# A change to a kernel

A Trainium2 kernel in raw Bass. Each change is traced through the code before it is run; then its result is given, and at the end why.

## The inputs

The reference program's inputs, by name, type and shape:

~~~text
L0_attn_x: float32 [4, 512, 512]
L0_attn_Wq: float32 [512, 16, 32]
L0_attn_bq: float32 [16, 32]
L0_attn_Wk: float32 [512, 16, 1]
L0_attn_bk: float32 [16, 1]
L0_attn_Wv: float32 [512, 16, 1]
L0_attn_bv: float32 [16, 1]
L0_ffn_weight: float32 [512, 512]
L0_ffn_bias: float32 [512]
L0_ffn_centroids: float32 [64, 512]
L0_ffn_assignments: int32 [512]
L0_c: float32 [4, 512]
L0_wmod: float32 [512, 3072]
L1_attn_w_q: float32 [512, 4096]
L1_attn_w_k: float32 [512, 1024]
L1_attn_w_v: float32 [512, 1024]
L1_attn_w_o: float32 [4096, 512]
L1_ffn_gate_wq: int32 [1792, 512]
L1_ffn_gate_scale: float32 [1792]
L1_ffn_up_wq: int32 [1792, 512]
L1_ffn_up_scale: float32 [1792]
L1_ffn_down_wq: int32 [512, 1792]
L1_ffn_down_scale: float32 [512]
L1_c: float32 [4, 512]
L1_wmod: float32 [512, 3072]
~~~

## The kernel

This version passes the check below. Parts that the changes do not touch are left out, as marked.

~~~python
from contextlib import ExitStack
import concourse.bass as bass
from concourse import mybir
ALU = mybir.AluOpType
ACT = mybir.ActivationFunctionType
AX = mybir.AxisListType
F32 = mybir.dt.float32
F32R = mybir.dt.float32r
BF16 = mybir.dt.bfloat16
I32 = mybir.dt.int32
P = 128
EPS = 1e-5
# ... lines 13 to 17 left out
def adaln_two_blocks(nc, x, Wq, bq, Wk, bk, Wv, bv, ffn_w, ffn_b, cent, assign, c0, wmod0,
                     w_q, w_k, w_v, w_o, gate_wq, gate_s, up_wq, up_s, down_wq, down_s, c1, wmod1, out):
    B, S, D = x.shape
    DC = D // P
    TB = S // P
    NT = B * TB
# ... lines 24 to 26 left out
    HD = P
    NQ = w_q.shape[1] // HD
    NKV = w_k.shape[1] // HD
    GQ = NQ // NKV
    F = gate_wq.shape[0]
    FC = F // P
    QSCALE = float(HD) ** -0.5
    PAIR = 2
    assert D == 512 and S == 512 and E0 * H0 == D and GQ * HD == D and F % P == 0
    x_t = x.rearrange("b (t p) d -> b p t d", p=P)
    out_t = out.rearrange("b (t p) d -> b p t d", p=P)
    mid = nc.dram_tensor("x_mid", [B, S, D], F32, kind="Internal").ap()
    mid_t = mid.rearrange("b (t p) d -> b p t d", p=P)
    att = nc.dram_tensor("attended", [B, S, D], F32, kind="Internal").ap()
    att_t = att.rearrange("b (t p) d -> b p t d", p=P)
    ctx = ExitStack()
    with ctx:
        names = [0]
        def sb(stack, name, shape, dt):
            names[0] += 1
            return stack.enter_context(nc.sbuf_tensor(f"{name}_{names[0]}", shape, dt))
        def sem(name):
            names[0] += 1
            return ctx.enter_context(nc.semaphore(f"{name}_{names[0]}"))
        ps = ctx.enter_context(nc.psum_tensor("ps", [P, 8, 512], F32))
        ident = sb(ctx, "ident", [P, P], F32)
        ident_b = sb(ctx, "ident_b", [P, P], BF16)
        mod = [sb(ctx, f"mod{layer}", [P, NM, B], F32) for layer in range(2)]
        mv_2 = sb(ctx, "mv_2", [P, NT, 2], F32)
        rstd_2 = sb(ctx, "rstd_2", [P, NT], F32)
        def gate_rows(pe, bank, layer, which, b):
            for c in range(DC):
                col = mod[layer][:, DC * which + c, b:b + 1].to_broadcast([P, P])
                last = nc.tensor.transpose(ps[:, bank, c * P:(c + 1) * P], col, ident[:])
            return last
        def mod_rows(bank, layer, wm, cT, column):
            for k in range(DC):
                last = nc.tensor.matmul(ps[0:B, bank, :], cT[:, layer, k, :], wm[:, k, column:column + D],
                                        start=(k == 0), stop=(k == DC - 1))
            return last
        def mods_finish(link, layer, turned_mods, first, end, tmp):
            m = mod[layer]
# ... lines 69 to 79 left out
        def tile_stats(link, xt, stats, mv):
            for t in range(TB):
                last = nc.vector.bn_stats(stats[:, t, :], xt[:, t, :])
# ... lines 83 to 87 left out
        def normalise(link, xt, mv, std, xh):
            link(nc.vector.reciprocal(std[:], std[:]))
            for t in range(TB):
                last = nc.vector.tensor_scalar(xh[:, t, :], xt[:, t, :], mv[:, t, 0:1], std[:, t:t + 1],
                                               ALU.subtract, ALU.mult)
            return last
        def turn_chunk(bank, xh, c):
            for t in range(TB):
                last = nc.tensor.transpose(ps[:, bank, t * P:(t + 1) * P], xh[:, t, c * P:(c + 1) * P], ident[:])
            return last
        def modulate(dst, bank, layer, scale, shift, c, b):
# ... lines 99 to 111 stand in the diff
            sp.dma_start(wk_in[:], wk_v[:, :, bass.ts(g, HD)]).then_inc(kv_in, 16)
            sp.dma_start(wv_in[:], wv_v[:, :, bass.ts(g, HD)]).then_inc(kv_in, 16)
        l0 = ExitStack()
        with l0:
            X = sb(l0, "X", [P, NT, D], F32)
            w_in = sb(l0, "w_in", [P, DC, D], F32)
            cen_in = sb(l0, "cen_in", [NCL, D], F32)
            bias_r = sb(l0, "bias_r", [P, D], F32)
            asg = sb(l0, "asg", [NCL, D], I32)
            ld_ffn = sem("ld_ffn")
            a = ExitStack()
            with a:
                wm0 = sb(a, "wm0", [P, DC, 6 * D], F32)
                wm1_b = sb(a, "wm1_b", [P, DC, 2 * D], F32)
# ... lines 126 to 132 stand in the diff
                bcat = sb(a, "bcat", [P, 3 * E0], F32)
                stats = sb(a, "stats", [P, TB, 6], F32)
                mv = sb(a, "mv", [P, TB, 2], F32)
                std = sb(a, "std", [P, TB], F32)
                xh = sb(a, "xh", [P, TB, D], F32)
                hT = sb(a, "hT", [P, DC, S], F32)
# ... lines 139 to 143 left out
                ld_c, ld_w, ld_b = (sem(n) for n in ("ld_c", "ld_w", "ld_b"))
                ld_wm = [sem(f"ld_wm{k}") for k in range(6)]
                ld_x = [sem(f"ld_x{b}") for b in range(B)]
                consts, silu_done, ct_turned, ct_copied = (sem(n) for n in ("consts", "silu", "ct_turned", "ct_copied"))
                rows_full, rows_copied, mods_ps, mods_done, chain = (sem(n) for n in (
                    "rows_full", "rows_copied", "mods_ps", "mods_done", "chain"))
                mrow = sb(a, "mrow", [B, 2, D], F32)
                var_done, std_done, xh_done, turned, hT_done = (sem(n) for n in ("var", "std", "xh", "turned", "hT"))
                projected, logits, ex_done, upd_done, wcat_done = (sem(n) for n in ("projected", "logits", "ex", "upd", "wcat"))
                gates_ps, x1_done = sem("gates_ps"), sem("x1")
                BANK_R, BANK_T, BANK_P, BANK_G = 0, 2, 6, 7
                turned_mods = [ps[:, BANK_P, TB * 3 * E0 + k * NM * B:TB * 3 * E0 + (k + 1) * NM * B] for k in range(2)]
                at_c = TB * 3 * E0 + 2 * NM * B
                turned_c = ps[:, BANK_P, at_c:at_c + 2 * DC * B]
                MODS = [(layer, v) for layer in range(2) for v in range(6)]
                MODS_BEHIND = {0: range(3, 5), 1: range(5, 7), 2: range(7, 10), 3: range(10, 12)}
                with nc.Block() as block:
                    @block.sync
                    def _(sp):
                        for layer, c in enumerate((c0, c1)):
                            sp.dma_start(c_in[:, layer, :], c).then_inc(ld_c, 16)
                        sp.dma_start(X[:, 0:TB, :], x_t[0]).then_inc(ld_x[0], 16)
# ... lines 166 to 175 left out
                        for b in range(1, B):
                            if b < 3:
                                load_wm(wm0[:, :, 2 * D * b:2 * D * (b + 1)], wmod0, b, ld_wm[b])
                            sp.dma_start(X[:, b * TB:(b + 1) * TB, :], x_t[b]).then_inc(ld_x[b], 16)
# ... lines 180 to 194 left out
                        pool.wait_ge(consts, 2)
                        nc.gpsimd.tensor_copy(ident_b[:], ident[:]).then_inc(consts, 1)
                        for b in range(B):
                            Xb = X[:, b * TB:(b + 1) * TB, :]
                            pool.wait_ge(upd_done, b + 1)
                            nc.gpsimd.tensor_tensor(Xb, Xb, upd[:], ALU.add).then_inc(x1_done, 1)
# ... lines 201 to 207 stand in the diff
                            act.wait_ge(var_done, b + 1)
                            nc.scalar.activation(std[:], mv[:, :, 1], ACT.Sqrt).then_inc(std_done, 1)
                        def transposed(b):
                            if b == 0:
                                act.wait_ge(mods_done, 1)
                            else:
# ... lines 214 to 217 left out
                        def copy_rows(m):
# ... lines 219 to 221 left out
                            nc.scalar.activation(mrow[:, m % 2, :], ps[0:B, BANK_R + m % 2, :], ACT.Copy).then_inc(rows_copied, 1)
# ... lines 223 to 236 left out
                    def _(dve):
# ... lines 238 to 242 left out
                        def statistics(b):
                            dve.wait_ge(ld_x[b], 16)
# ... lines 245 to 247 left out
                        def normal(b):
# ... lines 249 to 251 left out
                            normalise(link, X[:, b * TB:(b + 1) * TB, :], mv, std, xh).then_inc(xh_done, 1)
# ... lines 253 to 302 left out
                        mods_finish(link, 0, turned_mods[0], MOD_SB, 6, tmp_g)
                        mods_finish(link, 1, turned_mods[1], 0, 6, tmp_g)
                    @block.tensor
                    def _(pe):
                        pe.wait_ge(consts, 2)
                        pe.wait_ge(silu_done, 1)
# ... lines 309 to 315 stand in the diff
                            pe.wait_ge(xh_done, b + 1)
                            for c in range(DC):
                                if b >= 1:
                                    pe.wait_ge(hT_done, DC * (b - 1) + c + 1)
                                turn_chunk(BANK_T + c, xh, c).then_inc(turned, 1)
                        def make_rows(m):
                            layer, which = MODS[m]
# ... lines 323 to 325 left out
                            wm, first = (wm0, 0) if layer == 0 else (wm1_a, 0) if which < 4 else (wm1_b, 4)
                            mod_rows(BANK_R + m % 2, layer, wm, cT, D * (which - first)).then_inc(rows_full, 1)
                        def turn_rows(m):
                            layer, which = MODS[m]
                            pe.wait_ge(rows_copied, m + 1)
                            for c in range(DC):
                                k = (which * DC + c) * B
                                last = nc.tensor.transpose(turned_mods[layer][:, k:k + B], mrow[:, m % 2, c * P:(c + 1) * P],
# ... lines 334 to 364 left out
            f = ExitStack()
            with f:
# ... lines 367 to 372 left out
                xh = sb(f, "xh", [P, TB, D], F32)
                hT = sb(f, "hT", [P, DC, S], F32)
                hP = [sb(f, f"hP{i}", [P, 2, DC, S], F32R) for i in range(2)]
# ... lines 376 to 386 left out
                clid = sb(f, "clid", [NCL, 1], I32)
# ... lines 388 to 395 left out
                names_ = ("chain", "var", "std", "xh", "turned", "hT", "hi", "lo", "cen_ps", "cenT", "w_ps", "wf", "w_hi",
                          "w_lo", "lgps", "lg", "ex", "iota", "zeroed", "bias_hi", "bias", "top_done", "top_ps", "selb", "rsel_ps",
                          "rsel", "gate_ps", "gsel", "dense", "drained", "u_done", "x2", "stored",
                          "var_2", "std_2", "rstd_2", "xh_2", "turned_2", "hf_2", "hi_2", "lo_2")
                s = {n: sem("f_" + n) for n in names_}
                BANK_L, BANK_X = 0, 1
                BANK_T, BANK_D = 2, 6
                hf2 = [hT[:], xh[:]]
                with nc.Block() as block:
                    @block.sync
                    def _(sp):
                        for t in range(NT):
                            sp.wait_ge(s["x2"], t + 1)
                            sp.dma_start(mid_t[t // TB][:, t % TB, :], X[:, t, :]).then_inc(s["stored"], 16)
                        sp.wait_ge(s["stored"], 16 * NT)
# ... lines 411 to 426 left out
                    def _(act):
                        def root(b):
                            act.wait_ge(s["var"], b + 1)
                            nc.scalar.activation(std[:], mv[:, :, 1], ACT.Sqrt).then_inc(s["std"], 1)
                        def transposed(b):
                            if b >= 1:
                                act.wait_ge(s["lgps"], b)
                                act.wait_ge(s["lo"], DC * b)
# ... lines 435 to 440 left out
                        def drain(t):
# ... lines 442 to 444 left out
                            nc.scalar.activation(dense[:, t, :], ps[:, BANK_D + t % 2, :], ACT.Copy).then_inc(s["drained"], 1)
                        act.wait_ge(s["cen_ps"], 1)
                        nc.scalar.activation(cenT[:], ps[:, BANK_X, 0:DC * NCL].rearrange("p (c k) -> p c k", c=DC),
                                             ACT.Copy).then_inc(s["cenT"], 1)
                        for c in range(DC):
                            act.wait_ge(s["w_ps"], c + 1)
                            nc.scalar.activation(wf[:, c, :], ps[:, BANK_T + c, :], ACT.Copy).then_inc(s["wf"], 1)
                            nc.scalar.activation(wT[0][:, c, :], ps[:, BANK_T + c, :], ACT.Copy).then_inc(s["w_hi"], 1)
                            if c == 1:
                                root(0)
                        nc.scalar.activation(bias_hi[:], bias_r[0:ROW_LO + 1, :], ACT.Copy).then_inc(s["bias_hi"], 1)
                        act.wait_ge(s["zeroed"], 1)
                        nc.scalar.activation(bias_p[0:1, :], bias_r[0:1, :], ACT.Copy).then_inc(s["bias"], 1)
# ... lines 458 to 468 left out
                        nc.scalar.activation(rsel[:], ps[:, BANK_L, :], ACT.Copy).then_inc(s["rsel"], 1)
                        for i in range(PAIR):
                            tiles = slice(TB * i, TB * (i + 1))
                            act.wait_ge(s["var_2"], i + 1)
                            nc.scalar.activation(rstd_2[:, tiles], mv_2[:, tiles, 1], ACT.Sqrt).then_inc(s["std_2"], 1)
                            act.wait_ge(s["rstd_2"], i + 1)
                            for t in range(TB * i, TB * (i + 1)):
                                last = nc.scalar.activation(xh[:, t % TB, :], X[:, t, :], ACT.Identity, bias=shift[:, t:t + 1],
                                                            scale=rstd_2[:, t:t + 1])
                            last.then_inc(s["xh_2"], 1)
                            for c in range(DC):
# ... lines 480 to 483 left out
                                modulate(hA[0][:, c, i * S:(i + 1) * S], BANK_T + c, 1, MOD_CA, MOD_SA, c, i).then_inc(s["hi_2"], 1)
                        tiles = slice(TB * PAIR, NT)
                        act.wait_ge(s["var_2"], PAIR + 1)
                        nc.scalar.activation(rstd_2[:, tiles], mv_2[:, tiles, 1], ACT.Sqrt).then_inc(s["std_2"], 1)
                    @block.vector
                    def _(dve):
# ... lines 490 to 496 left out
                        def normal(b):
# ... lines 498 to 500 left out
                            normalise(link, X[:, b * TB:(b + 1) * TB, :], mv, std, xh).then_inc(s["xh"], 1)
# ... lines 502 to 511 left out
                        for b in range(B):
                            for c in range(DC):
                                dve.wait_ge(s["hi"], DC * b + c + 1)
                                nc.vector.tensor_tensor(hP[1][:, b % 2, c, :], hT[:, c, :], hP[0][:, b % 2, c, :].bitcast(F32),
                                                        ALU.subtract).then_inc(s["lo"], 1)
                            if b + 1 < B:
                                dve.wait_ge(s["xh"], b + 1)
# ... lines 519 to 560 left out
                        def inverse_2(i):
                            tiles = slice(TB * i, TB * (i + 1))
                            dve.wait_ge(s["std_2"], i + 1)
                            link(nc.vector.reciprocal(rstd_2[:, tiles], rstd_2[:, tiles]))
                            nc.vector.scalar_tensor_tensor(shift[:, tiles], mv_2[:, tiles, 0], -1.0, rstd_2[:, tiles],
                                                           ALU.mult, ALU.mult).then_inc(s["rstd_2"], 1)
                        def lows_2(i):
                            for c in range(DC):
                                dve.wait_ge(s["hi_2"], DC * i + c + 1)
                                nc.vector.tensor_tensor(hA[1][:, c, i * S:(i + 1) * S], hT[:, c, :],
                                                        hA[0][:, c, i * S:(i + 1) * S].bitcast(F32), ALU.subtract) \
# ... lines 572 to 589 left out
                        link(nc.vector.reciprocal(rstd_2[:, TB * PAIR:], rstd_2[:, TB * PAIR:]))
                    @block.tensor
                    def _(pe):
# ... lines 593 to 601 left out
                        def turn(b):
                            pe.wait_ge(s["xh"], b + 1)
                            for c in range(DC):
# ... lines 605 to 608 left out
                                turn_chunk(BANK_T + c, xh, c).then_inc(s["turned"], 1)
                        def linear(t):
# ... lines 611 to 616 left out
                            if r == 0:
                                pe.wait_ge(s["lo"], DC * (b + 1))
# ... lines 619 to 654 left out
                        for i in range(PAIR):
                            pe.wait_ge(s["xh_2"], i + 1)
                            for c in range(DC):
                                if i >= 1:
                                    pe.wait_ge(s["hi_2"], c + 1)
                                turn_chunk(BANK_T + c, xh, c).then_inc(s["turned_2"], 1)
        a = ExitStack()
        with a:
            NP = PAIR * TB
# ... lines 664 to 672 left out
            JOBS = ["V0", "K0", "Q0", "K1", "Q1", "V1"] + [f"Q{u}" for u in range(2, UNITS)] + \
                   [f"W{t}" for t in range(NP)]
            NJ = len(JOBS)
# ... lines 676 to 687 left out
            acc = sb(a, "acc", [P, NP, D], F32)
            wq_v = w_q.rearrange("(c p) n -> p c n", p=P)
            wo_v = w_o.rearrange("(g h p) n -> g p h n", p=P, h=GQ)
            wo_ld = sem("wo_ld")
            qkv_split, wo_split = sem("qkv_split"), sem("wo_split")
# ... lines 693 to 695 left out
            waits_seen = sem("waits_seen")
# ... lines 697 to 710 left out
            at = ExitStack()
            with at:
                with ExitStack() as early:
                    rows_1 = sb(early, "rows_1", [P, TB, D], F32)
                    hf = sb(early, "hf", [P, PAIR, DC, S], F32)
                kT = [sb(at, f"kT{i}", [P, PAIR, S], F32R) for i in range(2)]
                oT = [sb(at, f"oT{i}", [P, PAIR, GQ, S], F32R) for i in range(2)]
                vT = sb(at, "vT", [P, S], F32)
                V = [sb(at, f"V{i}", [P, PAIR, TB - 1, HD], F32R) for i in range(2)]
                qT = [sb(at, f"qT{i}", [P, 2, S - P], F32R) for i in range(2)]
# ... lines 721 to 729 left out
                job_full = sem("job_full")
                job_hi, kq_ready, v_copied = (sem(n) for n in ("job_hi", "kq_ready", "v_copied"))
                s_full, max_done, exp_done, rinv_done, p_ready = (sem(n) for n in (
                    "s_full", "max_done", "exp_done", "rinv_done", "p_ready"))
                t_full, t_hi, t_ready = (sem(n) for n in ("t_full", "t_hi", "t_ready"))
                o_full, o_hi, o_ready = (sem(n) for n in ("o_full", "o_hi", "o_ready"))
                w_hi, acc_done, cleared = (sem(n) for n in ("w_hi", "acc_done", "cleared"))
                gate_r = sb(at, "gate_r", [P, B, D], F32)
                mask = sb(at, "mask", [P, TB * P], F32)
                masked = sem("masked")
                gates_full, gates_copied, gated = (sem(n) for n in ("gates_full", "gates_copied", "gated"))
                n_xh, n_turned, n_hf, n_hi, n_lo = (sem("n_" + n) for n in ("xh", "turned", "hf", "hi", "lo"))
                ld_x = [sem(f"ld_x{i}") for i in range(PAIR)]
                stored = [sem(f"stored{t}") for t in range(NP)]
# ... lines 744 to 752 left out
                def full(g, name):
                    return NJ * g + (JOB[name] + 2)
# ... lines 755 to 758 left out
                def left(g, j):
                    name = JOBS[j]
                    if j < 0:
                        return acc_done, NP * g + (NP + j + 1)
                    if name[0] == "W":
                        return acc_done, NP * g + (NP + int(name[1:]) + 1)
# ... lines 765 to 767 left out
                with nc.Block() as block:
                    @block.sync
                    def _(sp):
                        for pair in range(B // PAIR):
                            if pair == 0:
                                load_q(sp, 0)
                            with sp.Fori(NKV * pair, NKV * (pair + 1)) as g:
                                sp.wait_ge(wo_split, GQ * g + GQ)
                                sp.dma_start(wo_in[:], wo_v[bass.ds(g % NKV, 1)].rearrange("g p h n -> p (g h) n")).then_inc(wo_ld, 16)
                                sp.wait_ge(qkv_split, NSPL * g + NSPL)
                                load_kv(sp, (g + 1) % NKV)
                                load_q(sp, (g + 1) % NKV)
                            for t in range(NP):
                                sp.wait_ge(gated, NP * pair + t + 1)
                                sp.dma_start(att_t[PAIR * pair + t // TB][:, t % TB, :], acc[:, t, :]).then_inc(stored[t], 16)
                        for t in range(NP):
                            sp.wait_ge(stored[t], 16 * (B // PAIR))
                    @block.gpsimd
                    def _(pool):
# ... lines 787 to 796 left out
                        for t in range(NP):
                            nc.gpsimd.memset(acc[:, t, :], 0.0).then_inc(cleared, 1)
                        pool.wait_ge(cleared, NP)
                        pool.sem_inc(wo_split, GQ)
                        for pair in range(B // PAIR):
                            with pool.Fori(NKV * pair, NKV * (pair + 1)) as g:
                                pool.wait_ge(wo_ld, 16 * g + 16)
                                pool.wait_ge(job_full, NJ * g + 1)
# ... lines 805 to 812 left out
                                split_qkv(pool, w_hi, HIS * g + HIS, lambda n: pool.wait_ge(job_full, full(g, last_use[n])))
                            for t in range(NP):
                                pool.wait_ge(acc_done, NP * NKV * (pair + 1) + t + 1)
# ... lines 816 to 818 left out
                            if pair + 1 < B // PAIR:
                                for t in range(NP):
                                    pool.wait_ge(stored[t], 16 * (pair + 1))
                                    nc.gpsimd.memset(acc[:, t, :], 0.0).then_inc(cleared, 1)
                    @block.tensor
                    def _(pe):
                        pe.sem_inc(job_full, 1)
                        for b in range(B):
                            gate_rows(pe, BANK_G[b], 1, MOD_GA, b).then_inc(gates_full, 1)
                        for pair in range(B // PAIR):
                            heads = NKV * pair
                            if pair >= 1:
# ... lines 831 to 833 left out
                                for i in range(PAIR):
                                    pe.wait_ge(n_xh, PAIR * (pair - 1) + i + 1)
                                    if i == 1:
                                        pe.wait_ge(acc_done, NP * heads + NP)
# ... lines 838 to 844 left out
                            with pe.Fori(NKV * pair, NKV * (pair + 1)) as g:
# ... lines 846 to 849 left out
                                def project(name, w, cols, b):
                                    bank = job_bank(name)
                                    for c in range(DC):
                                        for n, (i, k) in enumerate(((0, 0), (0, 1), (1, 0))):
                                            last = nc.tensor.matmul(ps[:, bank, :], w[i][:, c, cols],
                                                                    hT[k][:, c, b * S:(b + 1) * S],
                                                                    start=(c == 0 and n == 0), stop=(c == DC - 1 and n == 2))
                                    last.then_inc(job_full, 1)
# ... lines 858 to 909 left out
                                def out_project(t):
# ... lines 911 to 920 left out
                                    last.then_inc(job_full, 1)
# ... lines 922 to 955 left out
                                for t in range(TB, NP):
                                    out_project(t)
                    @block.scalar
                    def _(act):
                        def load_rows(pair):
                            nc.scalar.dma_start(probs_flat, mid_t[PAIR * pair]).then_inc(ld_x[0], 16)
                            nc.scalar.dma_start(rows_1[:], mid_t[PAIR * pair + 1]).then_inc(ld_x[1], 16)
                        act.sem_inc(exp_done, TB)
                        for b in range(B):
                            act.wait_ge(gates_full, b + 1)
                            nc.scalar.activation(gate_r[:, b, :], ps[:, BANK_G[b], :], ACT.Copy).then_inc(gates_copied, 1)
                        for pair in range(B // PAIR):
                            if pair >= 1:
                                act.wait_ge(t_full, NTJ * NKV * pair)
# ... lines 970 to 974 left out
                            with act.Fori(NKV * pair, NKV * (pair + 1)) as g:
                                def hi(name, dst, first, scale=1.0):
                                    j = JOB[name]
                                    act.wait_ge(job_full, full(g, JOBS[j]))
                                    bank = ps[:, BANK_J + j % 2, :]
                                    nc.scalar.activation(first, bank[:, 0:P], ACT.Copy, scale=scale)
                                    nc.scalar.activation(dst, bank[:, S - dst.shape[-1]:], ACT.Copy, scale=scale).then_inc(job_hi, 1)
                                def v_copy(b):
                                    j = JOB[f"V{b}"]
                                    act.wait_ge(job_full, full(g, JOBS[j]))
                                    nc.scalar.activation(vT[:], ps[:, BANK_J + j % 2, :], ACT.Copy).then_inc(v_copied, 1)
# ... lines 986 to 992 left out
                                def turned_hi(name, dst, col, single=None, single_col=0):
                                    act.wait_ge(t_full, turned(g, name))
                                    bank = ps[:, BANK_T + TJOB[name] % 2, :]
                                    if single is not None:
                                        nc.scalar.activation(single, bank[:, single_col:single_col + P], ACT.Copy)
                                    nc.scalar.activation(dst, bank[:, col:col + dst.shape[-1]], ACT.Copy).then_inc(t_hi, 1)
# ... lines 999 to 1016 left out
                                for u in range(UNITS):
                                    if u + 1 < UNITS:
                                        exps(u + 1)
                                    t_part(u, 0)
                                    t_part(u, 1)
                                    if u in STEP_Q:
                                        hi_q(STEP_Q[u])
                                    t_part(u, 2)
                                    act.wait_ge(o_full, UNITS * g + (u + 1))
# ... lines 1026 to 1031 stand in the diff
                        dve.sem_inc(o_ready, 1)
                        dve.sem_inc(acc_done, NP)
                        dve.wait_ge(masked, 2)
                        for pair in range(B // PAIR):
                            for i in range(PAIR if pair >= 1 else 0):
                                dve.wait_ge(ld_x[i], 16 * pair)
                                for t in range(TB):
                                    n = (PAIR * pair + i) * TB + t
                                    last = nc.vector.tensor_scalar(rows(i, t), rows(i, t), mv_2[:, n, 0:1], rstd_2[:, n:n + 1],
                                                                   ALU.subtract, ALU.mult)
                                last.then_inc(n_xh, 1)
                            for i in range(PAIR if pair >= 1 else 0):
                                for c in range(DC + 1):
                                    n = DC * (PAIR * (pair - 1) + i) + c
                                    if c < DC:
                                        dve.wait_ge(n_hf, n + 1)
                                        nc.vector.tensor_copy(hT[0][:, c, i * S:(i + 1) * S], hf[:, i, c, :]).then_inc(n_hi, 1)
                                    if c >= 1:
                                        dve.wait_ge(n_hi, n)
                                        nc.vector.tensor_tensor(hT[1][:, c - 1, i * S:(i + 1) * S], hf[:, i, c - 1, :],
                                                                hT[0][:, c - 1, i * S:(i + 1) * S].bitcast(F32),
                                                                ALU.subtract).then_inc(n_lo, 1)
                            with dve.Fori(NKV * pair, NKV * (pair + 1)) as g:
                                def lo(name, dst, hi_part, done, scale=1.0):
                                    j = JOB[name]
                                    dve.wait_ge(job_hi, NKQ * g + (KQ_JOBS.index(name) + 1))
                                    nc.vector.scalar_tensor_tensor(dst, ps[:, BANK_J + j % 2, S - dst.shape[-1]:], scale, hi_part.bitcast(F32),
                                                                   ALU.mult, ALU.subtract).then_inc(done, 1)
                                def lo_kq(name, dst, hi_part, scale=1.0):
                                    lo(name, dst, hi_part, kq_ready, scale)
# ... lines 1062 to 1089 left out
                                def add_out(t):
                                    j = JOB[f"W{t}"]
                                    dve.wait_ge(job_full, full(g, JOBS[j]))
# ... lines 1093 to 1116 left out
                                    nc.vector.tensor_tensor(oT[1][:, u // GQ, u % GQ, :], ps[:, BANK_V, :],
                                                            oT[0][:, u // GQ, u % GQ, :].bitcast(F32), ALU.subtract) \
                                        .then_inc(o_ready, 1)
                                    if u == 0:
                                        v_part(1)
                                for t in range(TB, NP):
                                    add_out(t)
# ... lines 1124 to 1194 stand in the diff
                    with sp.Fori(1, B) as n:
                        nxt = (n + 1) % B
                        sp.wait_ge(s["st"], 16 * TB * n)
                        sp.dma_start(xt[:, bass.ds((n + 1) % 2, 1)].rearrange("p k t d -> p (k t) d"),
                                     mid_t[bass.ds(nxt, 1)].rearrange("b p t d -> p (b t) d")).then_inc(s["ld_x"], 16)
                        for t in range(TB):
                            sp.wait_ge(s["x3"], TB * n + (TB + t - 1))
                            sp.dma_start(at[:, t % 2, :], att_t[bass.ds(nxt, 1), :, t, :].rearrange("b p d -> p (b d)")) \
                                .then_inc(ld_at[t % 2], 16)
                        for t in range(TB):
                            sp.wait_ge(s["y"], TB * n + (t + 1))
                            sp.dma_start(out_t[bass.ds(n, 1), :, t, :].rearrange("b p d -> p (b d)"),
                                         xt[:, bass.ds(n % 2, 1), t, :].rearrange("p k d -> p (k d)")).then_inc(s["st"], 16)
                    sp.wait_ge(s["st"], 16 * TB * B)
                @block.gpsimd
                def _(pool):
                    def add_attention(n, slot):
                        for t in range(TB):
                            pool.wait_ge(s["ld_x"], 16 * n + 32)
                            pool.wait_ge(ld_at[t % 2], 32 * n + 16 * (t // 2 + 1))
                            pool.sem_inc(waits_seen, 1)
                            x_ = xt[:, slot, t, :].rearrange("p k d -> p (k d)")
                            nc.gpsimd.tensor_tensor(x_, x_, at[:, t % 2, :], ALU.add).then_inc(s["x3"], 1)
                    add_attention(0, slice(1, 2))
                    with pool.Fori(1, B) as n:
                        add_attention(n, bass.ds((n + 1) % 2, 1))
# ... lines 1221 to 1230 stand in the diff
                    def modulated(r, b):
                        for c in range(DC):
                            act.wait_ge(s["turned"], DC * r + (c + 1))
                            act.wait_ge(s["lo"], DC * r + (c + 1))
                            bias = mod[1][:, DC * MOD_SB + c, bass.ds(b, 1)]
                            scale = mod[1][:, DC * MOD_CB + c, bass.ds(b, 1)]
# ... lines 1237 to 1239 left out
                    def batch(n, first):
                        for j in range(FC):
                            act.wait_ge(s["gate"], FC * n + (j + 1))
                            act.wait_ge(s["hid"], FC * n + (j + 1))
                            nc.scalar.activation(sg[:, j % 2, :], ps[:, 2 * (j % 2), :], ACT.Silu,
                                                 scale=gsc[:, j:j + 1]).then_inc(s["sg"], 1)
                            if first and j + AHEAD < FC:
                                for q in range(3 * (j + AHEAD), 3 * (j + AHEAD) + 3):
                                    cast(q)
                            act.wait_ge(s["hid"], FC * n + (j + 3))
                            nc.scalar.activation(hd[0][:, j, :], hid[:, j % 2, :], ACT.Copy).then_inc(s["hhi"], 1)
                            if j == J_ROOT:
# ... lines 1252 to 1259 stand in the diff
                    modulated(0, 0)
                    batch(0, True)
                    with act.Fori(1, B) as n:
                        batch(n, False)
                @block.vector
                def _(dve):
                    def statistics(r, tile, t):
                        dve.wait_ge(s["x3"], TB * r + (t + 1))
                        nc.vector.bn_stats(stats[:, t, :], tile).then_inc(s["stat"], 1)
                    def variances(r):
# ... lines 1270 to 1276 left out
                    def normal(r, tiles, dst):
# ... lines 1278 to 1280 left out
                        for t in range(TB):
                            nc.vector.tensor_scalar(dst[:, t, :], tiles(t), mv[:, t, 0:1], std[:, t:t + 1],
                                                    ALU.subtract, ALU.mult).then_inc(s["xh"], 1)
                    def lows(r):
                        for c in range(DC):
                            dve.wait_ge(s["hi"], DC * r + (DC + c + 1))
                            nc.vector.tensor_tensor(hT[1][:, c, :], hf[:, c % 2, :], hT[0][:, c, :].bitcast(F32),
                                                    ALU.subtract).then_inc(s["lo"], 1)
                    def prepare(q):
                        j = q // 3
                        dve.wait_ge(s["w_turned"], q + 1)
                        bank = ps[:, BANK_W + q % 3, 0:D // 2].bitcast(BF16)
                        if q % 3 < 2:
                            nc.vector.tensor_copy((gw, uw)[q % 3][:, :, j * P:(j + 1) * P],
                                                  bank.rearrange("p (c o) -> p c o", c=DC)).then_inc(s["prepped"], 1)
                        else:
                            nc.vector.tensor_copy(dw[:, j, :], bank).then_inc(s["prepped"], 1)
                    def batch(n, first, here, other):
                        for j in range(FC):
                            q = FC * n + j
                            dve.wait_ge(s["up"], q + 1)
                            dve.wait_ge(s["sg"], q + 1)
                            dve.wait_ge(s["hlo"], q + 1)
                            nc.vector.scalar_tensor_tensor(hid[:, j % 2, :], ps[:, 2 * (j % 2) + 1, :], usc[:, j:j + 1],
                                                           sg[:, j % 2, :], ALU.mult, ALU.mult).then_inc(s["hid"], 1)
                            if first and j + AHEAD < FC:
                                for w in range(3 * (j + AHEAD), 3 * (j + AHEAD) + 3):
                                    prepare(w)
                            dve.wait_ge(s["hhi"], q + 1)
                            nc.vector.tensor_tensor(hd[1][:, j, :], hid[:, j % 2, :], hd[0][:, j, :].bitcast(F32),
                                                    ALU.subtract).then_inc(s["hlo"], 1)
# ... lines 1312 to 1315 left out
                        normal(n + 1, other, xh)
                        for t in range(TB):
                            q = TB * n + t
                            dve.wait_ge(s["down"], q + 1)
                            gate = dgb[:, bass.ds(n, 1), :].rearrange("p b d -> p (b d)")
                            nc.vector.tensor_tensor(yt[:, t % 2, :], gate, ps[:, t, :], ALU.mult).then_inc(s["yt"], 1)
                            dve.wait_ge(s["yt"], q + 1)
                            nc.vector.tensor_tensor(here(t), here(t), yt[:, t % 2, :], ALU.add).then_inc(s["y"], 1)
                            if t == 0:
                                lows(n + 1)
                    dve.sem_inc(s["hid"], 2)
                    dve.sem_inc(s["lo"], 2)
                    dve.sem_inc(s["hlo"], 1)
                    dve.wait_ge(s["ld_x"], 16)
                    dve.wait_ge(ld_at_first, 16)
                    for t in range(TB + 1):
                        if t < TB:
                            nc.vector.tensor_tensor(xt[:, 0, t, :], xt[:, 0, t, :], at_first[:, t, :], ALU.add).then_inc(s["x3"], 1)
                        if t >= 1:
                            statistics(0, xt[:, 0, t - 1, :], t - 1)
# ... lines 1336 to 1338 left out
                    normal(0, lambda t: xt[:, 0, t, :], xt[:, 1])
# ... lines 1340 to 1342 left out
                    dve.wait_ge(s["ld_dsc"], 16)
                    for b in range(B):
                        dve.wait_ge(s["gates"], b + 1)
                        nc.vector.tensor_tensor(dgb[:, b, :], dsc[:], ps[:, b, :], ALU.mult).then_inc(s["dgb"], 1)
                    dve.wait_ge(ld_s, 32)
                    batch(0, True, lambda t: xt[:, 0, t, :], lambda t: xt[:, 1, t, :])
                    with dve.Fori(1, B) as n:
                        def tile(k):
                            return lambda t: xt[:, bass.ds((n + k) % 2, 1), t, :].rearrange("p k d -> p (k d)")
                        batch(n, False, tile(0), tile(1))
                @block.tensor
                def _(pe):
                    def turn(r, src):
                        pe.wait_ge(s["xh"], TB * r + TB)
# ... lines 1357 to 1359 left out
                    def turn_weights(q):
                        pe.wait_ge(s["cast"], q + 1)
                        if q >= 3:
                            pe.wait_ge(s["prepped"], q - 2)
                        bank = ps[:, BANK_W + q % 3, 0:D // 2].bitcast(BF16)
                        for c in range(DC):
                            last = nc.tensor.transpose(bank[:, c * P:(c + 1) * P], wb[:, q % WB, c * P:(c + 1) * P], ident_b[:])
                        last.then_inc(s["w_turned"], 1)
                    def down(n, t):
                        pe.wait_ge(s["hlo"], FC * n + FC)
                        for j in range(FC):
                            if j == FC - 1:
                                pe.wait_ge(s["hlo"], FC * n + (FC + 1))
                            for h in range(2):
                                last = nc.tensor.matmul(ps[:, t, :], hd[h][:, j, t * P:(t + 1) * P], dw[:, j, :],
                                                        start=(j == 0 and h == 0), stop=(j == FC - 1 and h == 1))
                        last.then_inc(s["down"], 1)
                    def batch(n, first):
                        for j in range(FC):
                            if j == 0:
                                pe.wait_ge(s["lo"], DC * n + (DC + 2))
                            if first:
                                pe.wait_ge(s["prepped"], 3 * j + 3)
                                if j < 2:
                                    pe.wait_ge(s["dgb"], 2 * j + 2)
                            elif j < 2:
                                pe.wait_ge(s["y"], TB * n + (2 * j + 2 - TB))
                            pe.wait_ge(s["hid"], FC * n + (j + 1))
                            for w, bank, done in ((gw, 2 * (j % 2), "gate"), (uw, 2 * (j % 2) + 1, "up")):
# ... lines 1389 to 1393 left out
                            if first and j + AHEAD < FC:
                                for q in range(3 * (j + AHEAD), 3 * (j + AHEAD) + 3):
                                    turn_weights(q)
                        down(n, 0)
                        if first:
                            pe.wait_ge(s["prepped"], NW)
                        turn(n + 1, xh)
                        for t in range(1, TB):
                            down(n, t)
                    for b in range(B):
                        gate_rows(pe, b, 1, MOD_GB, b).then_inc(s["gates"], 1)
                    for q in range(3):
                        turn_weights(q)
                    pe.wait_ge(s["prepped"], 3)
                    turn(0, xt[:, 1])
# ... lines 1409 to 1434 left out
~~~

## The check

Each version is built for the chip and then run in the instruction-level simulator with its race detector on. The run must end, and the outputs must be finite and agree with the reference within bounds. A version can fail by a data race, a semaphore race, a deadlock, NaN or inf, wrong values, a read of memory that it has not written, or a refusal by the build. The simulator fills memory that was never written with NaN and refuses most reads of bytes that still belong to an earlier tile. The race detector takes semaphore waits and drains, with what follows from them, as order. Queue order serves between TensorE's matmuls and transposes, except in the row-tile case below; on another engine it does not order a compute instruction's write after an earlier compute instruction's read, whatever the distance. It also counts as data races, when nothing orders them, two engines on one PSUM bank and 32-partition quadrant, reads included; two matmuls from different row tiles of one tiling mode into one bank and quadrant; and two Pool instructions in which different Q7 cores both read or both write the same 16 partitions, the cores being counted from each operand's start partition. A wait on an engine's compute instruction covers its earlier compute instructions. Most reads of SBUF or PSUM bytes last written under another tensor's name are refused, padding included.

## Change 1, to the kernel above

~~~diff
--- before.py
+++ after.py
@@ -99,13 +99,34 @@
             return nc.scalar.activation(dst, ps[:, bank, :], ACT.Identity,
                                         bias=mod[layer][:, DC * shift + c, b:b + 1],
                                         scale=mod[layer][:, DC * scale + c, b:b + 1])
+        WB = 4
+        wb = sb(ctx, "wb", [P, WB, D], BF16)
         with ExitStack() as early:
             wm1_a = sb(early, "wm1_a", [P, DC, 4 * D], F32)
+        with ExitStack() as late:
+            xt = sb(late, "xt", [P, 2, TB, D], F32)
+            xh_m = sb(late, "xh_m", [P, TB, D], F32)
+            at_first = sb(late, "at_first", [P, TB, D], F32)
+        raw = xh_m[:].bitcast(I32)
         second = ctx.enter_context(ExitStack())
         hA = [sb(second, f"hA{i}", [P, DC, PAIR * S], F32R) for i in range(2)]
         wk_in = sb(second, "wk_in", [P, DC, HD], F32)
         wv_in = sb(second, "wv_in", [P, DC, HD], F32)
         kv_in, q_in = sem("kv_in"), sem("q_in")
+        ld_raw = [sem(f"ld_raw{k}") for k in range(WB)]
+        ld_xm, ld_at_first, cast_done = sem("ld_xm"), sem("ld_at_first"), sem("cast_done")
+        g_v = gate_wq.rearrange("(j p) i -> j p i", p=P)
+        u_v = up_wq.rearrange("(j p) i -> j p i", p=P)
+        d_v = down_wq.rearrange("(o p) (j i) -> j p o i", p=P, i=P)
+        def load_weights(dma, q):
+            j, slot = q // 3, q % WB
+            if q % 3 < 2:
+                dma(raw[:, slot, :], (g_v, u_v)[q % 3][j]).then_inc(ld_raw[slot], 16)
+            else:
+                dma(raw[:, slot, :].rearrange("p (o i) -> p o i", i=P), d_v[j]).then_inc(ld_raw[slot], 16)
+        def cast_weights(act, q):
+            act.wait_ge(ld_raw[q % WB], 16 * (q // WB + 1))
+            nc.scalar.activation(wb[:, q % WB, :], raw[:, q % WB, :], ACT.Copy).then_inc(cast_done, 1)
         wk_v = w_k.rearrange("(c p) n -> p c n", p=P)
         wv_v = w_v.rearrange("(c p) n -> p c n", p=P)
         def load_kv(sp, g):
@@ -126,7 +147,6 @@
                 cT = sb(a, "cT", [P, 2, DC, B], F32)
                 tmp_g = sb(a, "tmp_g", [P, 2, DC, B], F32)
                 c_in = sb(a, "c_in", [B, 2, D], F32)
-                c_act = sb(a, "c_act", [B, 2, D], F32)
                 wq_in = sb(a, "wq_in", [P, DC, D], F32)
                 wcat = sb(a, "wcat", [P, DC, 3 * E0], F32)
                 bq_in = sb(a, "bq_in", [P, D], F32)
@@ -201,7 +221,7 @@
                     @block.scalar
                     def _(act):
                         act.wait_ge(ld_c, 32)
-                        nc.scalar.activation(c_act[:], c_in[:], ACT.Silu).then_inc(silu_done, 1)
+                        nc.scalar.activation(c_in[:], c_in[:], ACT.Silu).then_inc(silu_done, 1)
                         act.wait_ge(ct_turned, 1)
                         nc.scalar.activation(cT[:], turned_c.rearrange("p (l c b) -> p l c b", l=2, b=B), ACT.Copy).then_inc(ct_copied, 1)
                         def root(b):
@@ -309,7 +329,7 @@
                         for layer in range(2):
                             for c in range(DC):
                                 k = (layer * DC + c) * B
-                                last = nc.tensor.transpose(turned_c[:, k:k + B], c_act[:, layer, c * P:(c + 1) * P],
+                                last = nc.tensor.transpose(turned_c[:, k:k + B], c_in[:, layer, c * P:(c + 1) * P],
                                                            ident[0:B, 0:B])
                         last.then_inc(ct_turned, 1)
                         def turn(b):
@@ -1026,6 +1046,17 @@
                                     nc.scalar.activation(oT[0][:, u // GQ, u % GQ, :], ps[:, BANK_V, :], ACT.Copy).then_inc(o_hi, 1)
                                     if u == 0:
                                         v_part(1)
+                        act.wait_ge(job_full, NJ * NKV * (B // PAIR) + 1 - NP)
+                        for q in range(3):
+                            load_weights(nc.scalar.dma_start, q)
+                        nc.scalar.dma_start(xt[:, 0], mid_t[0]).then_inc(ld_xm, 16)
+                        for t in range(TB):
+                            act.wait_ge(stored[t], 16)
+                        nc.scalar.dma_start(at_first[:], att_t[0]).then_inc(ld_at_first, 16)
+                        load_weights(nc.scalar.dma_start, 3)
+                        nc.scalar.activation(rstd_2[:, 0:1], rstd_2[:, 0:1], ACT.Sqrt)
+                        for q in range(WB):
+                            cast_weights(act, q)
                     @block.vector
                     def _(dve):
                         dve.sem_inc(t_ready, 2)
@@ -1124,71 +1155,58 @@
         second.close()
         f = ExitStack()
         with f:
+            sb(f, "kept_xt", [P, 2, TB, D], F32)
+            sb(f, "kept_xh", [P, TB, D], F32)
+            with ExitStack() as early:
+                sb(early, "kept_at", [P, TB, D], F32)
+                dsc = sb(early, "dsc", [P, D], F32)
+            hd = [sb(f, f"hd{i}", [P, FC, S], F32R) for i in (1, 0)][::-1]
             gw = sb(f, "gw", [P, DC, F], F32R)
             uw = sb(f, "uw", [P, DC, F], F32R)
             dw = sb(f, "dw", [P, FC, D], F32R)
             gsc = sb(f, "gsc", [P, FC], F32)
             usc = sb(f, "usc", [P, FC], F32)
             dgb = sb(f, "dgb", [P, B, D], F32)
-            xt = sb(f, "xt", [P, 2, TB, D], F32)
             at = sb(f, "at", [P, 2, D], F32)
             stats = sb(f, "stats", [P, TB, 6], F32)
             mv = sb(f, "mv", [P, TB, 2], F32)
             std = sb(f, "std", [P, TB], F32)
-            xh = sb(f, "xh", [P, TB, D], F32)
+            xh = xh_m
             hT = [sb(f, f"hT{i}", [P, DC, S], F32R) for i in range(2)]
             sg = sb(f, "sg", [P, 2, S], F32)
             hid = sb(f, "hid", [P, 2, S], F32)
-            with ExitStack() as early:
-                at_first = sb(early, "at_first", [P, TB, D], F32)
-                dsc = sb(early, "dsc", [P, D], F32)
-            hd = [sb(f, f"hd{i}", [P, FC, S], F32R) for i in (1, 0)][::-1]
-            WB = 4
-            wb = sb(f, "wb", [P, WB, D], BF16)
             hf, yt = sg, hid
-            raw = xh[:].bitcast(I32)
             s = {n: sem("m_" + n) for n in ("x3", "stat", "stat_seen", "agg", "var", "std", "rstd", "xh", "turned", "hf", "hi",
-                                            "lo", "gate", "up", "sg", "hid", "hhi", "hlo", "down", "yt", "y", "cast",
-                                            "w_turned", "prepped", "gates", "dgb", "ld_dsc", "ld_x", "st")}
+                                            "lo", "gate", "up", "sg", "hid", "hhi", "hlo", "down", "yt", "y",
+                                            "w_turned", "prepped", "gates", "dgb", "ld_dsc", "st")}
             ld_s = sem("ld_s")
-            ld_raw = [sem(f"ld_raw{k}") for k in range(WB)]
+            s["ld_x"], s["cast"] = ld_xm, cast_done
             ld_at = [sem(f"ld_at{k}") for k in range(2)]
-            ld_at_first = sem("ld_at_first")
             BANK_T, BANK_W = 4, 5
             J_STAT, J_ROOT = 6, 12
             NW = 3 * FC
             AHEAD = 2
-            g_v = gate_wq.rearrange("(j p) i -> j p i", p=P)
-            u_v = up_wq.rearrange("(j p) i -> j p i", p=P)
-            d_v = down_wq.rearrange("(o p) (j i) -> j p o i", p=P, i=P)
             with nc.Block() as block:
                 @block.sync
                 def _(sp):
-                    sp.dma_start(xt[:, 0], mid_t[0]).then_inc(s["ld_x"], 16)
-                    sp.dma_start(at_first[:], att_t[0]).then_inc(ld_at_first, 16)
-                    def load_weights(q):
-                        if q >= WB:
-                            sp.wait_ge(s["cast"], q - WB + 1)
-                        j, slot = q // 3, q % WB
-                        if q % 3 < 2:
-                            sp.dma_start(raw[:, slot, :], (g_v, u_v)[q % 3][j]).then_inc(ld_raw[slot], 16)
-                        else:
-                            sp.dma_start(raw[:, slot, :].rearrange("p (o i) -> p o i", i=P), d_v[j]).then_inc(ld_raw[slot], 16)
-                    for q in range(WB):
-                        load_weights(q)
+                    def next_weights(q):
+                        sp.wait_ge(s["cast"], q - WB + 1)
+                        load_weights(sp.dma_start, q)
+                    for q in range(WB, 2 * WB):
+                        next_weights(q)
                     sp.dma_start(dsc[:], down_s.rearrange("(o d) -> o d", o=1).to_broadcast([P, D])).then_inc(s["ld_dsc"], 16)
                     with nc.allow_non_contiguous_dma("scales with the hidden width on partitions"):
                         sp.dma_start(gsc[:], gate_s.rearrange("(j p) -> p j", p=P)).then_inc(ld_s, 16)
                         sp.dma_start(usc[:], up_s.rearrange("(j p) -> p j", p=P)).then_inc(ld_s, 16)
-                    for q in range(WB, NW // 3):
-                        load_weights(q)
+                    for q in range(2 * WB, NW // 3):
+                        next_weights(q)
                     sp.wait_ge(s["turned"], DC)
                     sp.dma_start(xt[:, 1], mid_t[1]).then_inc(s["ld_x"], 16)
                     for t in range(TB):
                         sp.wait_ge(s["x3"], TB + t - 1)
                         sp.dma_start(at[:, t % 2, :], att_t[1][:, t, :]).then_inc(ld_at[t % 2], 16)
                     for q in range(NW // 3, NW):
-                        load_weights(q)
+                        next_weights(q)
                     for t in range(TB):
                         sp.wait_ge(s["y"], t + 1)
                         sp.dma_start(out_t[0][:, t, :], xt[:, 0, t, :]).then_inc(s["st"], 16)
@@ -1221,10 +1239,8 @@
                 @block.scalar
                 def _(act):
                     def cast(q):
-                        act.wait_ge(ld_raw[q % WB], 16 * (q // WB + 1))
-                        if q >= WB:
-                            act.wait_ge(s["w_turned"], q - WB + 1)
-                        nc.scalar.activation(wb[:, q % WB, :], raw[:, q % WB, :], ACT.Copy).then_inc(s["cast"], 1)
+                        act.wait_ge(s["w_turned"], q - WB + 1)
+                        cast_weights(act, q)
                     def root(r):
                         act.wait_ge(s["var"], r + 1)
                         nc.scalar.activation(std[:], mv[:, :, 1], ACT.Sqrt).then_inc(s["std"], 1)
@@ -1252,8 +1268,6 @@
                                 root(n + 1)
                         modulated(n + 1, (n + 1) % B)
                     act.sem_inc(s["hi"], DC)
-                    for q in range(WB):
-                        cast(q)
                     root(0)
                     for q in range(WB, 3 * AHEAD):
                         cast(q)
~~~

### Trace

1. Hunks in order.
 - Top of function: `wb` (4*512*2 = 4096 B per partition) becomes permanent. `xt` (16384 B), `xh_m` (8192 B) and `at_first` (8192 B) are allocated and closed before `second`. `raw` views `xh_m`. `ld_raw`, `ld_xm`, `ld_at_first`, `cast_done` and two helpers move up.
 - First block: `c_act` goes, and Silu runs in place on `c_in`. The transposes read `c_in`.
 - Attention block, scalar queue tail: a `job_full` wait, six DMAs, `stored` waits, a Sqrt on `rstd_2[:, 0:1]`, and casts 0 to 3.
 - Last phase: placeholders `kept_*`, a new order of allocations, `xh = xh_m`, `s["ld_x"]` and `s["cast"]` aliased. SP loses the first loads and uses `next_weights`.
 - Scalar of the last phase: `cast` always waits on `w_turned`, and the initial casts are gone.

2. Addresses. `late` closes before `second` opens, so `xt` starts where `hA[0]` starts. `hA[i]` is [P, 4, 1024] of 4 bytes, 16384 B each. So `xt` covers `hA[0]` exactly, `xh_m` the first half of `hA[1]`, `at_first` the second half. The total is 32768 B, the same as `wm1_a`, so neither `wk_in` nor `wv_in` is touched. After `second.close()`, `kept_xt`, `kept_xh`, `kept_at` take the same 16384, 8192 and 8192 B from the same base. The placeholders are never written, so bytes stay under the names `xt`, `xh_m`, `at_first`.

3. Space. First block: +4096 for `wb`, and `c_act` [B, 2, 512] of F32 gave back 4096, so net zero. Last phase: `wb` only moves from `f` to `ctx`, and `at_first`+`dsc` still share bytes with `hd`, so net zero. The cluster phase and the attention phase grow by 4096 B each. Their totals cannot be formed because several allocations are left out, so a small refusal risk remains.

4. Silu in place. `act.wait_ge(ld_c, 32)` covers both loads of `c_in`. Input and output patterns are identical. PE reads `c_in` after `pe.wait_ge(silu_done, 1)`. Printed lines show no other reader wanting the raw values.

5. Can the early DMAs overwrite `hA` while PE still projects? The wait is `NJ * NKV * (B // PAIR) + 1 - NP`. PE starts `job_full` at 1 and each job adds 1. `JOBS` ends with NP jobs `W`, so the value equals 1 plus every job up to the last group's last `Q`. Cross-check: `full(g, name)` is NJ*g + JOB + 2; with JOB = NJ-NP-1 and g = NKV*(B//PAIR)-1 it gives NJ*NKV*(B//PAIR) - NP + 1, the same number. Each job's increment sits on its last matmul, and the Trainium skill says MATMULs complete in program order. The remaining `out_project` jobs read attention outputs and `w_o`, as far as printed. Earlier writers of `hA` (DVE `n_hi`, `n_lo` for the second pair) must precede the projections that use them; the PE wait itself is in left-out lines, but without it the projections would be racing already.

6. Can `hA` be read by DVE at that time? `hT[0]...bitcast(F32)` is read only before the Fori of a pair, in the instructions that raise `n_lo`. It is covered with the same chain.

7. `at_first` reads `att_t[0]`. SP stores tile t < TB of pair 0 there, with `stored[t]` +16. Pair 1 stores into `att_t[2]`, and raises the same semaphore. Could pair 1's partial increments satisfy `act.wait_ge(stored[t], 16)`? Pool waits `stored[t]` at 16 before its memset of `acc`, and pair 1's store waits for `gated` after that. So the count reaches 16 by the first store alone. `mid_t[0]` was fully stored behind `sp.wait_ge(s["stored"], 16 * NT)` in an earlier block.

8. Sqrt on `rstd_2[:, 0:1]`. Column 0 was written in the cluster phase by ACT Sqrt and DVE reciprocal, so it is positive and initialised. In the attention block DVE reads columns `n = (PAIR * pair + i) * TB + t` with pair >= 1, thus 8 and above. Byte ranges differ. The last phase uses its own `std`, so the altered value of column 0 feeds nothing printed.

9. Casts 0 to 3. Each waits `ld_raw[q]` at 16, reads `raw` slot q (2 KiB under the name `xh_m`) and writes `wb` slot q, int32 to BF16 on ScalarE, which is the same instruction as the removed one. `wb` shares bytes with no other tensor. Count: `cast_done` reaches 4.

10. Last-phase SP. `next_weights(4)` waits cast 1, `next_weights(7)` waits cast 4, all four already made; so `dsc`, `gsc`, `usc` loads follow without needing anything of this block. q = 8 waits cast 5, which is `cast(4)` after `root(0)`; it needs `w_turned` 1, and PE turns q = 0 from cast 1. q = 9 needs cast 6, from `cast(5)` behind `w_turned` 2. q = 10 waits cast 7, made at j = 0 of `batch`. `root(0)` waits for variances from `xt` and `at_first`, whose loads wait on no one in this block, and DVE's `batch` waits `ld_s`, whose loads precede q = 8. No cycle appears.

11. Semaphore reuse. `ld_raw[0]` gets 16 from ACT, then 16 from SP only after cast 1, which waited 16. `ld_xm` gets 16 from ACT; DVE waits 16; the next +16 is behind `sp.wait_ge(s["turned"], DC)`, downstream of the first. Pool waits `16 * n + 32`, 32 at n = 0. Counts match.

12. Calls of `cast` without the old `if`: `range(WB, 3 * AHEAD)` gives 4 and 5, and `batch` starts at 3*(0+2) = 6. `q - WB + 1` is at least 1 everywhere.

13. New sharing in the last phase: `dsc` now lies 32768 B above the base, over `wk_in` (2048 B). The final prefetch into `wk_in` is consumed by Pool's `split_qkv` in the attention block; its `kv_in` wait is in left-out lines. `hd[1]` lies over `at_first` and `dsc`: DVE reads `at_first` under `x3`, which `statistics` waits for; `dsc` is read before `dgb`, PE waits `dgb` 2 at j = 0 and 4 at j = 1, while `hd[1]` reaches `dsc` at j = 4 (4*2048 = 8192 B).

14. `xh` as both `raw` and normalised rows: as before, `turn(n + 1, xh)` follows `prepped` NW; DVE's wait before writing is in left-out lines 1278 to 1280, in an unaltered relation.

15. Weighing. No fault is closed against the change. The riskiest new access is the ACT-queue load into `xt` over `hA[0]`, closed by `act.wait_ge(job_full, NJ * NKV * (B // PAIR) + 1 - NP)`. The residual risks are 4 KiB in two phases of unseen total, then a name in a left-out line that clashes. The forecast is a pass.

Verdict before the run: it passes the check (chance of passing: 85 in 100).

### Result

The version failed with a data race.

~~~text
RaceCondition: Single-core race (core 0)
READ(gsc_239) without proper synchronization with prior op WRITE(gsc_239) that updates ld_s_277 to 16, but this READ only waited on ld_s_277 >= 0. The prior op is SDMA packets on HWDGE queue of SP (qSPDynamicHW) engines 0,1,2,3,4,5,6,7,8,9,10,11,12,13,14,15 (#126 on engine 0).
Prior Instruction I-5539 :  SP DMACopy out=[dt.float32@gsc_239_set:[[14, 128], [1, 14], [1, 1]]] in=[dt.float32@in_L1_ffn_gate_scale_dram_set:[[1, 128], [128, 14], [1, 1]]] queue=qSPDynamicHW mode=Copy oob_is_err=True cce_op=AluOpType.bypass single_packet=False ant_dge_precooked=True  update:S[ld_s_277]+=16
Current Instruction I-5847 : ACT Activation wait:S[m_hid_265]>=1 out=[dt.float32@sg_248_set:[[1024, 128], [1, 512]]] in=[dt.float32@ps_set:[[4096, 128], [1, 512]], 0, dt.float32@gsc_239_set:[[14, 128], [1, 1]], 0] func=ActivationFunctionType.Silu  update:S[m_sg_264]++1
~~~

## Trying a fix

ACT's `Silu` at j = 0 of `batch(0, True)` reads `gsc` while the load behind `ld_s` may still be in flight; the message gives ACT's knowledge as `ld_s_277 >= 0`. Only DVE waits `ld_s` at 32. ACT's `hid` wait of 1 is met by DVE's early `sem_inc(s["hid"], 2)`, and the `gate` wait leads only to `dsc`, issued before `gsc`. Formerly load 4 followed `gsc` on SP's queue, so `cast(4)` waiting for `ld_raw[0]` likely lent the order. `for q in range(WB, 2 * WB)` now puts loads 4 to 7 first, and casts from 8 come after the first `Silu`. ACT needs its own wait at 32, covering both scale loads. This keeps the new load order. DVE's reads of `usc` and `dsc` already have waits.

~~~diff
--- before.py
+++ after.py
@@ -1273,4 +1273,5 @@
                         cast(q)
                     modulated(0, 0)
+                    act.wait_ge(ld_s, 32)
                     batch(0, True)
                     with act.Fori(1, B) as n:
~~~

The wait stands before every read of `gsc`, and 32 is reached only when both scale loads have landed. SP issues them after `next_weights(7)`, which needs cast 4, made in the earlier block, so no cycle arises. No space or other count changes. The remaining risk is a second fault later in the last phase, where left-out lines may also have leaned on the old load order; the printed readers of moved loads have waits. A pass is likely. Chance of passing: 90 in 100.

The patched version passed the check.

The run confirms that ACT's own wait closes the race and that no second fault stops the check; the patched version was not run on a chip. The patch cures the fault and keeps the new load order. Because 32 counts both loads, the first Silu also waits for `usc`, which it does not read. "Leads only to `dsc`" is too narrow: the `gate` wait also rests on `prepped` 3 and `lo`, though by the message none of them brought ACT any count of `ld_s`. No printed line shows another place to mend.

## Why change 1 failed

A read of what a DMA on SP's queue loads needs a wait from which it follows that the DMA's data has landed: a wait for its full increment, or one that comes to the same. That comes from the message and the Trainium skill's DMA page. Before the change ACT borrowed the order: the page has each engine's semaphore write land after that engine's earlier writes, and load 4, with 128 partitions, used the same 16 engines as `gsc`. A chip could read unlanded scales too; how often is not run.

The trace in hindsight. Step 10 fell short by what it left out. It rightly says "`dsc`, `gsc`, `usc` loads follow without needing anything of this block" and "DVE's `batch` waits `ld_s`", but tests the new order only for a cycle. That `gsc` has a reader on ACT was not asked.

Step 12 noted that, of this block's casts, 4 and 5 precede `batch`, and did not join this to the new place of loads 4 to 7. The printed `scale=gsc[:, j:j + 1]` and the lack of a printed ACT wait on `ld_s` show the gap.

Step 14 closes on "an unaltered relation", which is no proof. The address, `job_full` and `stored` arithmetic of steps 2, 5 and 7 recounts correctly. Step 15 ranked space and names as the residual risks, neither of which was the fault.

To carry over. When DMAs on one queue are reordered, list every engine that reads each moved load and find its own wait. A reader without one may have relied on waiting for a later DMA that now goes first.
